# A change to a kernel

A Trainium2 kernel in raw Bass. Each change is traced through the code before it is run; then its result is given, and at the end why.

## The inputs

The reference program's inputs, by name, type and shape:

~~~text
x: float32 [8, 64, 224, 224]
L0_conv_W_id: float32 [64, 64, 3, 3]
L0_conv_b_id: float32 [64]
L0_conv_W_dl: float32 [64, 64]
L0_conv_b_dl: float32 [64]
L0_conv_W_al: float32 [64, 64]
L0_conv_b_al: float32 [64]
L0_conv_W1_low: float32 [4, 64]
L0_conv_W2_low: float32 [64, 4]
L0_conv_W_dh: float32 [192, 192]
L0_conv_b_dh: float32 [192]
L0_conv_W_ah: float32 [192, 192]
L0_conv_b_ah: float32 [192]
L0_conv_W1_high: float32 [12, 192]
L0_conv_W2_high: float32 [192, 12]
L0_conv_W_enc: float32 [64, 256, 3, 3]
L0_conv_b_enc: float32 [64]
~~~

## The kernel

This version passes the check below. Parts that the changes do not touch are left out, as marked.

~~~python
from collections import namedtuple
from contextlib import ExitStack
import numpy as np
import concourse.bass as bass
from concourse import mybir
ALU = mybir.AluOpType
ACT = mybir.ActivationFunctionType
AX = mybir.AxisListType
F32 = mybir.dt.float32
F16 = mybir.dt.float16
B, C, H, W = 8, 64, 224, 224
HW = H * W
G = 32
P = 128
HALF = H // 2
EPS = 1e-5
TAPS = 9
WP = W + 2
R = 8
# ... lines 20 to 26 stand in the diff
NSET = 6
VR = 2 * R
LB = B - 1
CR = 8
NCH = HALF // CR
PER = CR // 2
ER = 8
NE = H // ER
EH = ER + 2
CH = 4
NTILE = W // 4
# ... lines 38 to 42 left out
EN = ER * W // 2
D_EVEN_AT = 6952
# ... lines 45 to 50 left out
SX = CR * W
ROWS = HR * P
DEC_LO = [-0.07576571478927333, -0.02963552764599851, 0.49761866763201545, 0.8037387518059161,
          0.29785779560527736, -0.09921954357684722, -0.012603967262037833, 0.0322231006040427]
DEC_HI = [-0.0322231006040427, -0.012603967262037833, 0.09921954357684722, 0.29785779560527736,
          -0.8037387518059161, 0.49761866763201545, 0.02963552764599851, -0.07576571478927333]
MX = [0, 0, 6, 0, 0, 1, 1, 4, 5, 1, 3, 0, 0, 0, 3, 2]
MY = [0, 1, 0, 5, 2, 0, 2, 0, 0, 6, 0, 4, 6, 3, 5, 2]
NK = len(MX)
NF = 7
SUM_L = float(np.sum(DEC_LO) ** 3)
SUM_H = float(np.sum(DEC_LO) ** 2 * np.sum(DEC_HI))
NG = 2 * NF
NS1 = 2 * H + NG
SUBBAND = [1, 2, 3]
Programs = namedtuple("Programs", "sync tensor scalar vector gpsimd")
Link = namedtuple("Link", "cleared einv_ready b32_in act_rows dve_rows first_split emx emax_part emax_all spread_max sx stat_in unit")
Ahead = namedtuple("Ahead", "load weights_load dummies pads norms spread build normed high full split edges root partners sets spread_rows clear first_seed conv_first conv_rest")
def input_transform():
    at = np.array([[p ** k for p in NODES] + [1.0 if k == 3 else 0.0] for k in range(4)])
    g = np.array([[p ** k for k in range(3)] for p in NODES] + [[0.0, 0.0, 1.0]])
    system = np.array([at[m] * g[:, k] for m in range(4) for k in range(3)])
    wanted = np.array([[float(j == m + k) for j in range(NI)] for m in range(4) for k in range(3)])
    b = np.linalg.lstsq(system, wanted, rcond=None)[0]
    b[np.abs(b) < 1e-12] = 0.0
    b[5] /= STEP ** 3
    return b
def constants():
# ... lines 79 to 85 left out
    low, high = circulant(DEC_LO, 4) @ level2, circulant(DEC_HI, 4) @ level2
# ... lines 87 to 90 left out
    moved = np.concatenate([low.T @ basis.T, high.T @ basis.T], axis=1)
    fh = np.concatenate([low.T[:, :HR], moved[:, :NF], high.T[:, :HR], moved[:, NF:], low.T[:, HR:], high.T[:, HR:]], axis=1)
    fw = np.zeros((H, 2, NI, NTILE))
    bt = input_transform()
    for t in range(NTILE):
        for j in range(NI):
            if 0 <= 4 * t - 1 + j < W:
                fw[:, 0, :, t] += low[4 * t - 1 + j][:, None] * bt[:, j]
                fw[:, 1, :, t] += high[4 * t - 1 + j][:, None] * bt[:, j]
# ... lines 100 to 136 left out
def conv_preact(nc, t, out):
    x = t["x"]
    scratch = nc.dram_tensor("row_filtered", (2, HALF, H, P), F32, kind="Internal").ap()
    with ExitStack() as top:
        def sb(stack, name, shape, dt=F32):
            return stack.enter_context(nc.sbuf_tensor(name, shape, dt))
        def sem(stack, name):
            return stack.enter_context(nc.semaphore(name))
        ps = top.enter_context(nc.psum_tensor("ps", [P, 8, 512], F32))
        psum = [ps[:, i, :] for i in range(8)]
        partner = sb(top, "partner", [P, 3, P])
        mv_all = sb(top, "mv_all", [P, LB, 2])
        norm_all = sb(top, "norm_all", [P, B, 2])
        w_max = sb(top, "w_max", [P, 1])
        b_id = sb(top, "b_id", [P, 1])
        big = sb(top, "big", [P, 2 * ROWS])
        early, e_map = big[:, 0:2 * SX], big[:, 2 * SX:2 * ROWS]
        rows = [big[0:HALF, k * ROWS:k * ROWS + ROWS].rearrange("w (r s c) -> w r s c", r=HR, s=2) for k in range(2)]
        pool_of = sb(top, "pool_of", [P, C * W])
        e_max = sb(top, "e_max", [P, 4])
        einv = sb(top, "einv", [P, 1])
        emx = sb(top, "emx", [P, 7])
        unit = sb(top, "unit", [P, 1])
        shift = sb(top, "shift", [P, 4])
        rows_out = [sem(top, f"rows_out{k}") for k in range(2)]
        step_in = [sem(top, f"step_in{k}") for k in range(2)]
        with ExitStack() as mid:
            images, ahead = main(nc, x, t, out, ps, psum, sb, sem, top, pool_of, early, e_map, partner, mv_all, norm_all, w_max, unit)
            shared = [sb(mid, f"shared{k}", [P, NI * 3 * C]) for k in range(2)]
# ... lines 166 to 173 left out
            assert late + 4 * C <= ROWS
            xg = [pool_of[0:HALF, GS * g:GS * g + GS].rearrange("h (a c w) -> h a c w", a=2, c=CG) for g in range(NGR)]
            at = [0]
            def carve(lanes, n, dt, pattern, **sizes):
                v = pool_of[0:lanes, at[0]:at[0] + n]
                at[0] += n
                return (v if dt is F32 else v.bitcast(dt)).rearrange(pattern, **sizes)
            s_in = [carve(HALF, 2 * CH * P, F32, "w (h r e) -> w h r e", h=2, r=CH) for k in range(2)]
            scale_row = carve(P, C, F32, "p c -> p c")
            bias_row = carve(P, 2 * C, F32, "p (s c) -> p s c", s=2)
            halo_hl = carve(HALF, 2 * P, F16, "w (h k e) -> w h k e", h=2, k=2)
            assert at[0] <= 2 * GS
            fw = carve(HALF, 2 * 2 * VW, F16, "w (h b n) -> w h b n", h=2, b=2)
            assert at[0] <= 3 * GS
            s_hl = [carve(HALF, 2 * CH * P, F16, "w (h r k e) -> w h r k e", h=2, r=CH, k=2) for k in range(2)]
            in_second = at[0] - 2 * CH * P
            halo = pool_of[0:HALF, in_second:in_second + 2 * P].rearrange("w (h r e) -> w h r e", h=2, r=1)
            assert in_second + 2 * P <= 3 * GS <= at[0]
            inside = carve(P, 3 * NTILE, F16, "p (a b n) -> p a b n", a=3, b=2)
            spot = at[0]
            assert spot == D_EVEN_AT - 4 * MN and 3 * GS <= spot <= 4 * GS - 7 * C
            ab = carve(P, 4 * MN, F32, "p (k a n) -> p k a n", k=2, a=2)
            d_even = carve(P, 2 * EH * VW, F16, "p (b r s n) -> p b r s n", b=2, r=EH, s=2)
            bw = carve(P, 2 * C, F16, "p (i e) -> p i e", i=4)
            records7 = carve(P, NREC * 6, F32, "p (n k) -> p n k", k=6)
            assert at[0] <= SMALL_AT
# ... lines 200 to 208 left out
            sx = [early[:, SX // 2 * i:SX // 2 * i + SX // 2] for i in range(4)]
# ... lines 210 to 214 left out
            with ExitStack() as pre:
                u_sum = sb(pre, "u_sum", [HALF, 2, NG, C])
                mv = sb(pre, "mv", [HALF, C, 2])
# ... lines 218 to 222 left out
                c3 = {n: placed[n] if n in placed else sb(pre, n, list(t[n].shape)) for n in names}
                first = before_maps(nc, x, t, scratch, psum, sb, sem, rows, rows_out, step_in, xg, pool_of, spot, u_sum, mv, names, c3, partner, fw, halo, s_in,
                                    s_hl, halo_hl, shared, spare, w_max, b_id, scale_row, bias_row, norm_all, u32, b32, even,
                                    inside, e_max, einv, top, d_even, bw, link)
            maps = encoder(nc, x, t, scratch, rows[1], rows_out, step_in, ps, psum, sb, sem, top, weff, u32, b32, bn, b16, shift, inside, e_max, einv, b_id, early,
                           e_map, mv_all, fw, s_in, s_hl, halo_hl, d_even, ab, bw, records7, scale_row, bias_row, ahead, link)
# ... lines 229 to 260 left out
def shifted_rows(engine, v, bias_row):
    bias = bias_row[0:HALF, :, :].rearrange("w s c -> w (s c)").unsqueeze(1)
# ... lines 263 to 266 left out
def before_maps(nc, x, t, scratch, psum, sb, sem, rows, rows_out, step_in, xg, pool_of, spot, u_sum, mv, names, c3, partner, fw, halo, s_in,
# ... lines 268 to 270 left out
    with ExitStack() as s1:
# ... lines 272 to 277 left out
        root = sb(s1, "root", [P, 1])
# ... lines 279 to 288 left out
        diag = shared[1][0:C, 0:2 * C].rearrange("p (k c) -> p k c", k=2)
# ... lines 290 to 362 left out
        after = {"mean": 3, "variance": 9, "project": 15, "weigh": 23, "squeeze": 29, "excite": 33, "bias": 39,
                 "weights0": 45, "weights1": 49, "weights2": 53, "weights3": 57}
        stage_at = {n: s for s, n in after.items()}
        small, low_bank = psum[7], psum[6]
        def sync(sp):
            def load(k):
                wc, g = k // NGR, k % NGR
                for a, b, signal in ((0, 2, pair_in), (2, CG, group_in[0])) if k == 0 else ((0, CG, group_in[g]),):
                    for hc in range(2):
                        src = x[0, g * CG + a:g * CG + b, hc * HALF:hc * HALF + HALF, wc * HALF:wc * HALF + HALF]
                        sp.dma_start(xg[g][:, hc, a:b, :], src.rearrange("c h w -> h c w")).then_inc(signal, 16)
# ... lines 374 to 387 left out
            for s in range(2):
                sp.dma_start(w32[C * s:C * s + C, :, :], t["w_id"]).then_inc(w_in, 16)
# ... lines 390 to 423 left out
            for lane in (0, 32):
                sp.dma_start(b32[lane:lane + 6, :], brow.rearrange("a k y i e -> a (k y) (i e)")).then_inc(b32_in, 16)
# ... lines 426 to 431 left out
        def tensor(pe):
# ... lines 433 to 477 left out
            def bias():
# ... lines 479 to 545 left out
        def scalar(act):
            def excite():
# ... lines 548 to 551 left out
                act.activation(was_low, c3["wa_low"][:, :], ACT.Identity, scale=sg[0:C, 0:1]).then_inc(was_ready, 1)
                act.activation(bs[0:C, 0:1], c3["ba"][0:C, 0:1], ACT.Identity, scale=sg[0:C, 0:1]).then_inc(was_ready, 1)
# ... lines 554 to 558 left out
            def bias():
                act.wait_ge(sum_ready, 6)
                act.wait_ge(brow_zero, 1)
                for j, v in enumerate((-7 / 9, 14 / 9, 2 / 9, 28 / 27)):
                    act.activation(brow[:, 0, :, j, :], s_taps, ACT.Copy, scale=v).then_inc(brow_ready, 1)
                act.wait_ge(e_done, 1)
                for j, kx, v in ((0, 0, -1.0), (3, 2, -64 / 27)):
                    for n in range(2):
                        g = psum[6 + n][0:1, 0:CUT[n + 1] - CUT[n]].rearrange("p (y x e) -> p y x e", x=3, e=C)
                        act.activation(brow[:, 1, 2 * n:2 + n, j, :], g[:, :, kx, :], ACT.Copy, scale=v).then_inc(ends_ready, 1)
# ... lines 569 to 600 left out
        def vector(dve):
# ... lines 602 to 606 left out
            def spread(pairs):
# ... lines 608 to 622 left out
            def mean():
# ... lines 624 to 629 left out
                dve.tensor_tensor(dev[:, 0, :], dev[:, 0, :], mv[:, :, 1], ALU.add).then_inc(dev_ready, 1)
                step(dve.tensor_tensor_reduce(masked[:, 0, :], gm, c3["ident"][:, :], -1.0, 0.0, ALU.mult, ALU.add,
                                              neg_m[:, 0:1]))
            def variance():
# ... lines 634 to 636 left out
                dve.tensor_tensor_reduce(masked[:, 1, :], gvar.rearrange("p g a -> p (g a)"), c3["ident"][:, :],
                                         1.0, 0.0, ALU.mult, ALU.add, lane_var[:, 0:1]).then_inc(var_ready, 1)
            def second_project():
# ... lines 640 to 648 left out
                scale, shift = norm_all[:, 0, 0:1], norm_all[:, 0, 1:2]
# ... lines 650 to 665 left out
            def weigh():
# ... lines 667 to 672 left out
                dve.tensor_tensor(y[:, :], yd[:, :], yb[:, :], ALU.add).then_inc(y_ready, 1)
# ... lines 674 to 683 left out
            def bias():
# ... lines 685 to 771 left out
        def gpsimd(pool):
# ... lines 773 to 776 left out
            pool.tensor_tensor(root[:, :], lane_var[:, :], mhalf[:, :], ALU.pow).then_inc(root_ready, 1)
# ... lines 778 to 795 left out
def encoder(nc, x, t, scratch, rows_last, rows_out, step_in, ps, psum, sb, sem, top, weff, u32, b32, bn, b16, shift, inside, e_max, einv, b_id, early, e_map,
            mv_all,
            fw, s_in, s_hl, halo_hl, d_even, ab, bw, records, scale_row, bias_row, ahead, link):
    cleared, einv_ready, b32_in, act_rows, dve_rows, first_split, emx, _, _, spread_max, sx, stat_in, unit = link
    with ExitStack() as s4:
        d = [d_even, sb(s4, "d_odd", [P, 2, EH, 2, VW], F16)]
# ... lines 802 to 819 left out
        conv_done = sem(top, "conv_done")
# ... lines 821 to 827 left out
        map_done = sem(top, "map_done")
# ... lines 829 to 848 left out
        def part_of(n):
            v = e_map[:, n * EN:(n + 1) * EN] if n < NE else early[:, (n - NE) * EN:(n - NE + 1) * EN]
# ... lines 851 to 856 left out
        def sync(sp):
            def load(u):
                if u == HALF // CH - 1:
                    sp.wait_ge(rows_out[1], 80)
                sp.wait_ge(s_split, u - 3)
                for wc in range(2):
                    sp.dma_start(s_in[u % 2][:, wc, 0:rows_of(u), :].rearrange("w r e -> w (r e)"),
                                 scratch[wc, :, CH * u + 1:CH * u + 1 + rows_of(u), :].rearrange("w r e -> w (r e)"))\
                      .then_inc(step_in[u % 2], 16)
# ... lines 866 to 879 left out
            for u in (4, 5):
                load(u)
# ... lines 882 to 884 left out
            for step in range(NE):
                for i in range(CPS):
                    if i in (1, CPS - 1) and 2 * step + 6 + i // 2 // 3 < NU:
                        load(2 * step + 6 + i // 2 // 3)
                    if step:
                        load_stats(CPS * (step - 1) + 4 + i)
                if step < 3:
                    write(step + 1)
            sp.wait_ge(gen_done, tile_of(NE - 2, ER - 1))
            sp.wait_ge(aggregated, LB)
            ahead.weights_load(sp)
            for k in range(2):
# ... lines 897 to 902 stand in the diff
                if tile in (0, 1, 1 + CH):
                    pe.wait_ge(first_split, 1 + (tile + CH - 1) // CH)
                if tile == 1:
                    pe.wait_ge(act_rows, 5 * C // 2)
                    pe.wait_ge(dve_rows, 3 * C // 2)
                if k >= 3:
# ... lines 909 to 938 left out
            def conv(step, bank, pair):
                n = step % 2
                for place, i in enumerate(pair):
# ... lines 942 to 944 left out
                    for k, (a, b, sw, ky) in enumerate(pieces):
                        if step == 0 and place == 0 and k == 0:
                            pe.wait_ge(cleared, 3)
                            pe.wait_ge(weights_high, PAIRS.index(pair) + 1)
                        if step == 0 and place == 0 and k == 12:
                            pe.wait_ge(weights_low, PAIRS.index(pair) + 1)
# ... lines 951 to 964 left out
            for step in range(NE):
# ... lines 966 to 976 left out
                if step == NE - 1:
                    pe.wait_ge(pads_set, 1)
                    ahead.clear(pe, d[1][:, 0, 2, :, :].rearrange("p s w -> p (s w)"), range(4))
                    ahead.spread_rows(pe)
# ... lines 981 to 983 left out
                if step == NE - 2:
                    pe.wait_ge(aggregated, LB)
                    ahead.partners(pe)
# ... lines 987 to 989 left out
                conv(step, 6, (3, 4)).then_inc(conv_done, 1)
                if step:
                    pe.wait_ge(z_done, step)
                conv(step, 4, (0, 5)).then_inc(conv_done, 1)
            ahead.conv_first(pe)
            pe.wait_ge(ab_done, NE)
            pe.wait_ge(z_done, NE)
            ahead.conv_rest(pe)
        def scalar(act):
# ... lines 999 to 1007 left out
            def put(step):
# ... lines 1009 to 1012 left out
                for k in range(4):
                    ins = act.activation(o[:, k, :], z_of(step)[:, k, :], ACT.Identity, scale=e_max[:, k:k + 1], bias=b_id[:, 0:1])
                ins.then_inc(map_done, 1)
            def scale(step):
# ... lines 1017 to 1024 left out
                for k in (3, 1, 2):
                    ins = act.activation(side[:, k, :], ab[:, k % 2, 1, :], ACT.Identity, scale=2.0 ** k, bias=shift[:, k:k + 1])
                ins.then_inc(scaled, 1)
            def positive(step):
                act.wait_ge(z_done, step + 1)
                act.activation(side_of(step), z_of(step), ACT.Relu, scale=99.0).then_inc(pos_done, 1)
            def copy_second(step):
                act.wait_ge(conv_done, 2 * step + 1)
# ... lines 1033 to 1036 left out
                act.activation(ab[:, 1, :, :], ps[:, 5:7, MN:2 * MN], ACT.Identity, bias=shift[:, 0:1]).then_inc(second_copied, 1)
            def high_weights(g):
                act.activation(of_nodes(weff[0], g), of_nodes(u32, g), ACT.Identity, scale=einv[:, 0:1]).then_inc(weights_high, 1)
            def full_weights(g):
                act.activation(of_nodes(u32, g), of_nodes(u32, g), ACT.Identity, scale=einv[:, 0:1]).then_inc(weights_full, 1)
            def bias():
                act.wait_ge(cleared, 3)
                act.activation(bw[0:6, :, :].rearrange("p i e -> p (i e)"), b32[0:6, :], ACT.Identity, scale=einv[0:6, 0:1])
                act.activation(b16[32:38, :], b32[32:38, :], ACT.Identity, scale=einv[32:38, 0:1])
                act.activation(bn[0:38, :], b32[0:38, :], ACT.Identity, scale=einv[0:38, 0:1]).then_inc(bias_high, 1)
            def inner_bias():
                act.wait_ge(bias_summed, 1)
                for k, v in enumerate((1 / 2, 17 / 6, -13 / 18, 371 / 54)):
                    act.activation(shift[:, k:k + 1], psum[7][:, P:P + 1], ACT.Copy, scale=v * 9 / 14).then_inc(shift_set, 1)
            def between(tile):
                if tile == 2:
                    act.wait_ge(einv_ready, 1)
                if tile == 10:
                    bias()
                if tile in (2, 7, 13):
                    high_weights((2, 7, 13).index(tile))
                if tile in (6, 11, 15):
                    full_weights((6, 11, 15).index(tile))
                if tile in (4, 9):
                    split_hi((4, 9).index(tile) + 2)
# ... lines 1062 to 1064 left out
            for step in range(NE):
                m = (step + 1) % 2
                if step:
                    act.wait_ge(conv_done, 2 * step)
# ... lines 1069 to 1096 left out
                if step == 0:
                    split_hi(5)
                    for k in range(4):
                        act.activation(e_max[:, k:k + 1], emx[:, 6:7], ACT.Copy, scale=0.01 * STEP ** k).then_inc(e_max_set, 1)
                if step == NE - 1:
                    ahead.high(act, 1)
                    scale(step)
                    ahead.full(act, 1)
# ... lines 1105 to 1108 left out
            act.wait_ge(map_done, NE)
        def vector(dve):
# ... lines 1111 to 1115 left out
            def stat(j):
# ... lines 1117 to 1123 left out
                ins = dve.bn_stats(records[:, 2 * (k % CHN) + i, :], sx[k % 4][:, i * NT:i * NT + NT])
# ... lines 1125 to 1129 left out
            def pairs(step):
                dve.wait_ge(second_copied, step + 1)
                dve.tensor_tensor(ab[:, 0, :, :], ps[:, 5:7, 0:MN], ab[:, 1, :, :], ALU.add)
                ins = dve.tensor_tensor(ab[:, 1, :, :], ps[:, 5:7, 0:MN], ab[:, 1, :, :], ALU.subtract)
                ins.then_inc(ab_done, 1)
            def outer(step):
                dve.wait_ge(z_part, step + 1)
                dve.wait_ge(conv_done, 2 * step + 2)
                z = z_of(step)
                dve.tensor_tensor(z[:, 0, :], psum[4][:, 0:MN], z[:, 0, :], ALU.add)
                dve.tensor_tensor(z[:, 3, :], psum[4][:, MN:2 * MN], z[:, 3, :], ALU.add).then_inc(z_done, 1)
            ahead.dummies(dve)
            for k in range(FIRST):
                lo(k, 0, 1 + k)
            for step in range(NE):
                m = (step + 1) % 2
                if step and step + 1 < NE:
                    dve.wait_ge(conv_done, 2 * step)
# ... lines 1148 to 1157 left out
                if step == NE - 1:
                    outer(step - 1)
                    dve.wait_ge(conv_done, 2 * NE - 2)
                    dve.wait_ge(carried, NE - 1)
                    dve.wait_ge(stat_used, NCK)
                    ahead.spread(dve)
                    ahead.pads(dve)
                    ahead.build(dve)
                    ahead.split(dve, 0)
# ... lines 1167 to 1169 left out
                if step == NE - 2:
                    ahead.norms(dve)
# ... lines 1172 to 1175 left out
            ahead.split(dve, 1)
            outer(NE - 1)
        def gpsimd(pool):
# ... lines 1179 to 1195 left out
            def inner(step):
# ... lines 1197 to 1204 left out
                pool.tensor_tensor(z[:, 0, :], ab[:, 0, 0, :], ab[:, 0, 1, :], ALU.add)
                pool.wait_ge(scaled, step + 1)
                for k in (3, 1, 2):
                    ins = pool.tensor_tensor(z[:, k, :], side[:, k, :], ab[:, k % 2, 0, :], ALU.add)
                ins.then_inc(z_part, 1)
            def both_rows(step):
                pool.wait_ge(map_done, step + 1)
                if step % NB in MINIMAL:
                    rows = e_map[:, step * EN:(step + 1) * EN].rearrange("p (g q w) -> p g q w", g=2, q=2)
                    pool.tensor_tensor(rows[:, :, 1, :], rows[:, :, 1, :], rows[:, :, 0, :], ALU.add).then_inc(map_summed, 1)
            def leaky(step):
                pool.wait_ge(pos_done, step + 1)
                pool.tensor_tensor(z_of(step), z_of(step), side_of(step), ALU.add).then_inc(leaky_done, 1)
# ... lines 1218 to 1233 left out
            for step in range(NE):
# ... lines 1235 to 1250 left out
                if step == NE - 2:
                    pool.wait_ge(gen_done, tile_of(NE - 2, ER - 1))
                    pool.wait_ge(stat_used, NCK)
                    pool.wait_ge(leaky_done, step)
                    ahead.edges(pool)
                    ahead.root(pool)
                    ahead.sets(pool)
            inner(NE - 1)
            leaky(NE - 1)
            both_rows(NE - 2)
            both_rows(NE - 1)
        return Programs(sync, tensor, scalar, vector, gpsimd)
def main(nc, x, t, out, ps, psum, sb, sem, top, pool_of, early, e_map, partner, mv_all, norm_all, w_max, unit):
# ... lines 1264 to 1270 stand in the diff
            return tail[:, late[0] - n:late[0]]
        def f16_rows(v, rows):
            return v.bitcast(F16).rearrange("p (r w) -> p r w", r=rows)
        def pooled(at, n):
            return pool_of[:, at:at + n]
        def weights_of(v):
            return v.bitcast(F16).rearrange("p (h s k e) -> p h s k e", h=2, s=NSET, k=3)
        AT_HI0 = D_EVEN_AT
        AT_W0 = AT_HI0 + 3 * HI_N
# ... lines 1280 to 1303 stand in the diff
        small = [SMALL_AT]
        def tiny(n):
            small[0] += n
            assert small[0] <= C * W
            return pool_of[:, small[0] - n:small[0]]
        quad = tiny(8 * LB).rearrange("p (a j k) -> p a j k", a=4, k=2)
        gsum = tiny(2 * LB).rearrange("p (k j) -> p k j", k=2)
        gmean, gvar, half7, root = [tiny(LB) for _ in range(4)]
        dev, dev2 = [tiny(4 * LB).rearrange("p (a j) -> p a j", a=4) for _ in range(2)]
        newt = tiny(2 * LB).rearrange("p (k j) -> p k j", k=2)
        x_in = [sem(top, f"x_in{i}") for i in range(XS)]
        weights_in = sem(top, "weights_in")
# ... lines 1316 to 1326 left out
        sums_split = sem(top, "sums_split")
# ... lines 1328 to 1334 left out
        twice_ready = sem(top, "twice_ready")
        m1_done = sem(top, "m1_done")
        b_seeded = sem(top, "b_seeded")
# ... lines 1338 to 1341 left out
        stored = [sem(top, f"stored{i}") for i in range(2)]
        partners_done = sem(top, "partners_done5")
        chain = sem(top, "chain")
        var_ready = sem(top, "var_ready5")
        root_ready = sem(top, "root_ready5")
        normed = sem(top, "normed")
        sets_made = sem(top, "sets_made")
        rows_spread = sem(top, "rows_spread")
        building = sem(top, "building")
        built = sem(top, "built")
        TOP, BOTTOM = 0, NB - 1
        up, dn = slice(0, C), slice(C, P)
        ND, NW = B * len(DIRECT), B * len(MINIMAL)
        def direct(j):
            return divmod(j, len(DIRECT))[0], DIRECT[j % len(DIRECT)]
        def minimal(j):
            return divmod(j, len(MINIMAL))[0], MINIMAL[j % len(MINIMAL)]
        def place_d(j):
            return 2 * j - 1 if j else 0
        def place_w(j):
            return min(2 * j + 2, ND + NW - 1)
        def band_at(k):
            return minimal(k // 2 - 1 + k % 2) if k == ND + NW - 1 or k and k % 2 == 0 else direct((k + 1) // 2)
        def fill_of(i, b):
            if b == TOP:
                return 2 * i if i else 1
            return 2 * i + 3 if i < B - 1 else 2 * B
        def load(sp, k):
            if k >= ND + NW:
                return
            i, b = band_at(k)
            if k >= XS:
                sp.wait_ge(split_done, k - XS + 1)
            for s in (1, 0):
                lo_row, hi_row = 0, RH
                if b == TOP and s == 0:
                    lo_row = 1
                if b == BOTTOM and s == 1:
                    hi_row = RH - 1
                row0 = HALF * s + R * b - 1
                sp.dma_start(xs[k % XS][C * s:C * s + C, lo_row * W:hi_row * W],
                             x[i, :, row0 + lo_row:row0 + hi_row, :].rearrange("c h w -> c (h w)")).then_inc(x_in[k % XS], 16)
        def landed(engine, k):
# ... lines 1385 to 1391 stand in the diff
        def high(act, j):
            i, b = direct(j)
            k = place_d(j)
            landed(act, k)
            if b == TOP:
                act.wait_ge(filled, fill_of(i, b))
            if j >= 2:
                act.wait_ge(g_done, 2 * j - 2)
            act.activation(x_hi[j % 2][:, :, 1:1 + W], xs[k % XS].rearrange("p (r w) -> p r w", w=W), ACT.Identity,
                           scale=norm_all[:, i, 0:1], bias=norm_all[:, i, 1:2]).then_inc(hi_ready, 1)
        def full(act, j):
            i, b = direct(j)
            v = xs[place_d(j) % XS]
            act.activation(v, v, ACT.Identity, scale=norm_all[:, i, 0:1], bias=norm_all[:, i, 1:2]).then_inc(full_ready, 1)
        def split(dve, j):
            i, b = direct(j)
# ... lines 1408 to 1410 left out
            ins = dve.tensor_tensor(x_lo[p][:, :, 1:1 + W], xs[place_d(j) % XS].rearrange("p (r w) -> p r w", w=W),
                                    x_hi[p][:, :, 1:1 + W], ALU.subtract)
            if b == TOP:
# ... lines 1414 to 1416 left out
                ins = dve.memset(x_lo[p][up, 0, :], 0.0)
            ins.then_inc(split_done, 1)
        def seed_direct(act, j, g):
            i, b = direct(j)
            if j:
                act.wait_ge(g_read[g], j)
            act.activation(g_bank[g], e_rows[:, :, b, g, :, :].rearrange("p r q w -> p r (q w)"), ACT.Identity,
                           scale=lane(r_out, i), bias=lane(mean_r, i)).then_inc(g_seeded, 1)
        def first_seed(act):
# ... lines 1426 to 1428 left out
        def pads(dve):
            for p in range(2):
                for buf in (x_hi[p], x_lo[p]):
                    dve.memset(buf[:, :, 0:1], 0.0)
                    dve.memset(buf[:, :, WP - 1:WP], 0.0).then_inc(pads_set, 1)
        def dummies(dve):
            dve.memset(half7, -0.5).then_inc(dummies_set, 1)
        def norms(dve):
# ... lines 1437 to 1445 left out
            step(dve.tensor_reduce(gsum[:, 0, :], quad[:, :, :, 0].rearrange("p a j -> p j a"), AX.X, ALU.add))
# ... lines 1447 to 1451 left out
            step(dve.tensor_tensor(dev[:, :, :], dev2[:, :, :], quad[:, :, :, 1], ALU.add))
            step(dve.tensor_reduce(gsum[:, 1, :], dev[:, :, :].rearrange("p a j -> p j a"), AX.X, ALU.add))
            dve.tensor_scalar(gvar[:, :], gsum[:, 1, :], 0.25, EPS, ALU.mult, ALU.add).then_inc(var_ready, 1)
            dve.wait_ge(root_ready, 1)
            step(dve.tensor_tensor(newt[:, 0, :], root[:, :], root[:, :], ALU.mult))
            step(dve.tensor_tensor(newt[:, 1, :], newt[:, 0, :], gvar[:, :], ALU.mult))
            step(dve.tensor_scalar(newt[:, 0, :], newt[:, 1, :], -0.5, 1.5, ALU.mult, ALU.add))
            step(dve.tensor_tensor(norm_all[:, 1:B, 0], root[:, :], newt[:, 0, :], ALU.mult))
            step(dve.scalar_tensor_tensor(norm_all[:, 1:B, 1], gmean[:, :], -1.0, norm_all[:, 1:B, 0], ALU.mult, ALU.mult))
# ... lines 1461 to 1467 left out
            dve.tensor_scalar(mean_r2, mean_r, 2.0, None, ALU.mult)
            dve.tensor_scalar(v_half, v_one, 0.5, None, ALU.mult)
            dve.tensor_scalar(v_neg, v_one, -0.5, None, ALU.mult)
            dve.wait_ge(weights_in, 48)
            for i in range(B):
                ins = dve.tensor_scalar(diag[:, i, :], ident[0:C, :], r_out[0:C, i:i + 1], None, ALU.mult)
            ins.then_inc(normed, 1)
        def partners(pe):
# ... lines 1476 to 1479 left out
        def spread_rows(pe):
            pe.wait_ge(normed, 1)
            pe.matmul(psum[7][:, 0:B * C], unit[0:C, 0:1].broadcast_to((C, P)), diag.rearrange("p i e -> p (i e)"), start=True, stop=True)\
              .then_inc(rows_spread, 1)
        def spread(dve):
            dve.wait_ge(rows_spread, 1)
            dve.tensor_copy(r_rows.rearrange("p i e -> p (i e)"), psum[7][:, 0:B * C]).then_inc(building, 1)
        def sets(pool):
            count = [0]
            def step(ins):
                count[0] += 1
# ... lines 1491 to 1497 stand in the diff
            step(pool.tensor_tensor(of(4), of(3), of(1), ALU.subtract))
            step(pool.tensor_tensor(of(3), of(3), of(1), ALU.add))
            step(pool.tensor_scalar(of(4), of(4), 0.5, None, ALU.mult))
# ... lines 1501 to 1512 stand in the diff
                ins = dve.scalar_tensor_tensor(v[:, s, 1, :], ident, lane(a, i), v[:, s, 1, :], ALU.mult, ALU.add)
            ins.then_inc(building, 1)
            dve.wait_ge(building, n + 2)
            hi, lo = [wt[i % 2][:, k, 3 * h:3 * h + 3, :, :].rearrange("p s k e -> p (s k e)") for k in range(2)]
            w32 = v.rearrange("p s k e -> p (s k e)")
            dve.tensor_copy(hi, w32).then_inc(building, 1)
            dve.wait_ge(building, n + 3)
            dve.tensor_tensor(lo, w32, hi, ALU.subtract).then_inc(building, 1)
            dve.wait_ge(building, n + 4)
            dve.sem_inc(building, 1)
        def build(dve):
            for h in range(2):
                build_part(dve, 0, h)
        def clear(pe, data, banks):
            for k in banks:
                mm = pe.matmul(psum[k][:, 0:NT], data[:, 0:P], data[:, 0:NT], start=True, stop=True)
            mm.then_inc(banks_set, 1)
        def product(pe, i, s, v, rows_of, bank, last):
            for kx in range(3):
                for h, u in ((0, 0), (1, 0), (0, 1)):
                    for r in range(2):
                        lanes = slice(C * r, C * r + C)
                        for k in range(2):
                            mm = pe.matmul(psum[bank + r][C * k:C * k + C, 0:NT], wt[i % 2][lanes, h, s, kx, :],
                                           v[u][lanes, rows_of(k), kx:kx + W], start=False, stop=last and kx == 2 and u == 1, skip_group_check=True)
            return mm
        def row(pe, j, g, ky):
            i, b = direct(j)
            return product(pe, i, ky, (x_hi[j % 2], x_lo[j % 2]), lambda k: slice(4 * k + 2 * g + ky, 4 * k + 2 * g + ky + 2), 2 * g, ky == 2)
        def first_direct(pe, j):
            pe.wait_ge(split_done, place_d(j) + 1)
            pe.wait_ge(g_seeded, 2 * j + 1)
            if direct(j)[1] == TOP:
                pe.wait_ge(building, 10 * direct(j)[0] + 11)
# ... lines 1547 to 1557 left out
        def product_m2(pe, j):
            pe.wait_ge(sums_split, j + 1)
            pe.wait_ge(a_seeded, j + 1)
            sums_product(pe, j, 4, lambda k: slice(12 + 2 * k, 14 + 2 * k)).then_inc(m2_done, 1)
        def product_m1(pe, j):
            pe.wait_ge(twice_ready, j + 1)
            sums_product(pe, j, 3, lambda k: slice(8 + 2 * k, 10 + 2 * k)).then_inc(m1_done, 1)
        def product_m0(pe, j):
            pe.wait_ge(b_seeded, j + 1)
# ... lines 1567 to 1570 left out
        def conv_first(pe):
# ... lines 1572 to 1574 left out
        def conv_rest(pe):
            clear(pe, x_hi[0].rearrange("p r w -> p (r w)"), range(4, 8))
            last_direct(pe, 0)
        def edges(pool):
            pool.memset(xs[0][up, 0:W], 0.0).then_inc(filled, 1)
        def root_of(pool):
            pool.wait_ge(dummies_set, 1)
            pool.wait_ge(var_ready, 1)
            pool.tensor_tensor(root, gvar, half7, ALU.pow).then_inc(root_ready, 1)
        def sync(sp):
            def store(i, b, p):
                for s in range(2):
                    for k in range(2):
                        row0 = HALF * s + R * b + 4 * k
                        sp.dma_start(out[i, :, row0:row0 + 4, :].rearrange("c h w -> c (h w)"),
                                     stage[p][C * k:C * k + C, s, :, :].rearrange("c g n -> c (g n)")).then_inc(stored[p], 16)
            def store_direct(j):
                for g in range(2):
                    sp.wait_ge(g_read[g], j + 1)
                store(*direct(j), 0)
            def store_minimal(j):
# ... lines 1596 to 1609 stand in the diff
        def scalar(act):
            def diffs_high(j):
                i, b = minimal(j)
                act.wait_ge(diffs_ready, j + 1)
                if j:
                    act.wait_ge(odd_done, j)
                act.activation(v_hi[:, 0:R, 1:1 + W], xs[place_w(j) % XS][:, 0:R * W].rearrange("p (r w) -> p r w", w=W), ACT.Identity,
                               scale=norm_all[:, i, 0:1]).then_inc(diffs_hi, 1)
            def sums_high(j):
                i, b = minimal(j)
                act.wait_ge(sums_ready, j + 1)
                if j:
                    act.wait_ge(m1_done, j)
                act.activation(v_hi[:, R:VR, 1:1 + W], sums.rearrange("p (r w) -> p r w", w=W), ACT.Identity,
                               scale=norm_all[:, i, 0:1]).then_inc(sums_hi, 1)
            def double(j):
                i, b = minimal(j)
# ... lines 1627 to 1633 stand in the diff
                if j:
                    act.wait_ge(stored[1], 64 * j)
                act.activation(stage[1][:, :, :, 0:W], a_bank.rearrange("p r (g w) -> p r g w", g=2), ACT.Identity,
                               scale=lane(m_out, i)).then_inc(even_read, 1)
            def read_second(j):
                i, b = direct(j)
                if j:
                    act.wait_ge(stored[0], 64 * j)
                act.wait_ge(g_done, 2 * j + 2)
                act.activation(stage[0][:, :, 1, :], g_bank[1], ACT.Identity, scale=lane(m_out, i)).then_inc(g_read[1], 1)
            def seed_minimal(j):
# ... lines 1645 to 1647 left out
                act.activation(a_bank.rearrange("p r (g w) -> p r g w", g=2), e_rows[:, :, b, :, 0, :], ACT.Identity,
                               scale=lane(r_out, i), bias=lane(mean_r, i)).then_inc(a_seeded, 1)
            act.wait_ge(banks_set, 2)
            for q in range(-1, NW):
                if q >= 0:
                    diffs_high(q)
                if q >= 0 and q + 2 < ND:
                    high(act, q + 2)
                if q >= 0:
                    double(q)
                if q >= 0 and q + 2 < ND:
                    full(act, q + 2)
                if q + 2 < ND:
# ... lines 1661 to 1667 left out
                if q + 1 < ND:
                    read_second(q + 1)
                if q + 2 < ND:
                    seed_direct(act, q + 2, 1)
        def vector(dve):
            def neighbour_sums(j):
                i, b = minimal(j)
                k = place_w(j)
                if j:
                    dve.wait_ge(sums_split, j)
# ... lines 1678 to 1680 left out
                v = xs[k % XS].rearrange("p (r w) -> p r w", w=W)
                odd, even = v[:, 1:R:2, :], v[:, 2:R + 1:2, :]
                half = [sums[:, CH * W * h:CH * W * h + CH * W].rearrange("p (r w) -> p r w", w=W) for h in range(2)]
                dve.scalar_tensor_tensor(half[0], odd, lane(neg_two, i), even, ALU.add, ALU.add)
                dve.tensor_tensor(half[1], even, odd, ALU.subtract).then_inc(sums_ready, 1)
            def differences(j):
                v = xs[place_w(j) % XS]
                dve.wait_ge(sums_ready, j + 1)
                dve.tensor_tensor(v[:, 0:R * W], v[:, 0:R * W], v[:, 2 * W:RH * W], ALU.subtract).then_inc(diffs_ready, 1)
            def sums_low(j):
                i, b = minimal(j)
                dve.wait_ge(sums_hi, j + 1)
                dve.scalar_tensor_tensor(v_lo[:, R:VR, 1:1 + W], sums.rearrange("p (r w) -> p r w", w=W), norm_all[:, i, 0:1],
                                         v_hi[:, R:VR, 1:1 + W], ALU.mult, ALU.subtract).then_inc(sums_split, 1)
            def diffs_low(j):
                i, b = minimal(j)
                dve.wait_ge(diffs_hi, j + 1)
                dve.scalar_tensor_tensor(v_lo[:, 0:R, 1:1 + W], xs[place_w(j) % XS][:, 0:R * W].rearrange("p (r w) -> p r w", w=W),
                                         norm_all[:, i, 0:1], v_hi[:, 0:R, 1:1 + W], ALU.mult, ALU.subtract).then_inc(split_done, 1)
            def read_first(j):
                i, b = direct(j)
                if j:
                    dve.wait_ge(stored[0], 64 * j)
                dve.wait_ge(g_done, 2 * j + 1)
                dve.tensor_scalar(stage[0][:, :, 0, :], g_bank[0], lane(m_out, i), None, ALU.mult).then_inc(g_read[0], 1)
            def seed_odd(j):
                dve.wait_ge(m1_done, j + 1)
# ... lines 1708 to 1719 stand in the diff
            dve.wait_ge(banks_set, 2)
# ... lines 1721 to 1733 stand in the diff
                    split(dve, q + 2)
                if q >= 0:
                    seed_odd(q)
                if q + 1 < NW:
                    differences(q + 1)
                    sums_low(q + 1)
            odd_rows(NW - 1)
        def tensor(pe):
            pe.wait_ge(v_pads_set, 4)
            for q in range(NW):
                j = q + 1
                if j < ND:
                    first_direct(pe, j)
                product_m2(pe, q)
                if j < ND:
                    middle_direct(pe, j)
                product_m1(pe, q)
                if j < ND:
# ... lines 1752 to 1754 left out
        def gpsimd(pool):
# ... lines 1756 to 1758 left out
            def fill_top(i):
                k = place_d(len(DIRECT) * i)
                pool.wait_ge(split_done, k - XS + 1)
                pool.memset(xs[k % XS][up, 0:W], 0.0).then_inc(filled, 1)
            def fill_bottom(i):
                k = place_w(len(MINIMAL) * i + len(MINIMAL) - 1)
                pool.wait_ge(split_done, k - XS + 1)
                pool.tensor_copy(xs[k % XS][dn, (RH - 1) * W:RH * W], mean[dn, i:i + 1].broadcast_to((C, W))).then_inc(filled, 1)
            for i in range(B):
                if i + 1 < B:
                    fill_top(i + 1)
                fill_bottom(i)
        ahead = Ahead(load=load, weights_load=weights_load, dummies=dummies, pads=pads, norms=norms, spread=spread, build=build,
                      normed=lambda act: act.wait_ge(normed, 1), high=high, full=full, split=split, edges=edges, root=root_of, partners=partners,
                      sets=sets, spread_rows=spread_rows, clear=clear, first_seed=first_seed, conv_first=conv_first, conv_rest=conv_rest)
        return Programs(sync, tensor, scalar, vector, gpsimd), ahead
def kernel(**inputs):
    import concourse.bacc as bacc
    from concourse.bass_utils import run_bass_kernel_spmd
    a = {k.replace("L0_conv_", ""): np.asarray(v) for k, v in inputs.items()}
    r1 = C // 16
    def columns(low, high):
        m = np.zeros((96, 3), np.float32)
        m[:C, 0], m[:, 1], m[:, 2] = low, high[:96], high[96:]
        return m
    enc = a["W_enc"].transpose(1, 2, 3, 0).reshape(4 * C, TAPS * C)
    arrays = dict(
        constants(),
        x=a["x"],
        w_id=a["W_id"].transpose(1, 2, 3, 0).reshape(C, TAPS, C),
# ... lines 1789 to 1807 left out
    out = nc.dram_tensor("out", (B, C, H, W), F32, kind="ExternalOutput").ap()
# ... lines 1809 to 1811 left out
~~~

## The check

Each version is built for the chip and then run in the instruction-level simulator with its race detector on. The run must end, and the outputs must be finite and agree with the reference within bounds. A version can fail by a data race, a semaphore race, a deadlock, NaN or inf, wrong values, a read of memory that it has not written, or a refusal by the build. The simulator fills memory that was never written with NaN and refuses most reads of bytes that still belong to an earlier tile.

## Change 1, to the kernel above

~~~diff
--- before.py
+++ after.py
@@ -20,7 +20,7 @@
 NB = HALF // R
 RH = R + 2
 NT = 2 * W
-XS = 3
+XS = 4
 NREC = HALF // 2
 MINIMAL = (2, 4, 6, 8, 10, 12, 13)
 DIRECT = tuple(b for b in range(NB) if b not in MINIMAL)
@@ -897,6 +897,8 @@
                 ahead.load(sp, k)
             sp.wait_ge(conv_done, 2 * NE)
             ahead.load(sp, 2)
+            sp.wait_ge(map_done, NE)
+            ahead.load(sp, 3)
         def tensor(pe):
             def gen(tile, lhs):
                 k = tile if tile < FIRST else (tile - FIRST) % ER
@@ -1264,7 +1266,7 @@
     HI_N, V_N = RH * WP // 2, VR * WP // 2
     SET_N, TMP_N = NSET * 3 * C, NSET * 3 * C // 2
     with ExitStack() as s5:
-        tail = sb(s5, "tail", [P, RH * W + 4 * NT * 2 + V_N + SET_N + TMP_N])
+        tail = sb(s5, "tail", [P, RH * W + 4 * NT * 2 + V_N + SET_N + SET_N // 2])
         late = [0]
         def carve(n):
             late[0] += n
@@ -1280,24 +1282,23 @@
         AT_R = AT_W0 + SET_N
         AT_S = AT_R + B * C
         assert AT_S + 2 * CH * W <= SMALL_AT - NREC * 6
-        xs = [pooled(0, RH * W), pooled(RH * W, RH * W), carve(RH * W)]
-        base = pooled(2 * RH * W, SET_N).rearrange("p (s k e) -> p s k e", s=NSET, k=3)
-        twice = pooled(2 * RH * W + SET_N, 4 * W).rearrange("p (r n) -> p r n", r=2)
-        assert 2 * RH * W + SET_N + 4 * W <= D_EVEN_AT
+        xs = [pooled(0, RH * W), pooled(RH * W, RH * W), carve(RH * W), pooled(2 * RH * W, RH * W)]
+        assert 3 * RH * W <= D_EVEN_AT
         x_hi = [f16_rows(pooled(AT_HI0, HI_N), RH), f16_rows(pooled(AT_HI0 + 2 * HI_N, HI_N), RH)]
-        x_lo = [f16_rows(pooled(AT_HI0 + HI_N, HI_N), RH), f16_rows(early[:, RH * W:RH * W + HI_N], RH)]
+        x_lo = [f16_rows(pooled(AT_HI0 + HI_N, HI_N), RH), f16_rows(early[:, V_N:V_N + HI_N], RH)]
         sums = pooled(AT_S, 2 * CH * W)
-        first_made = sums[:, 0:TMP_N].rearrange("p (s k e) -> p s k e", s=NSET // 2, k=3)
+        made = sums[:, 0:TMP_N].rearrange("p (s k e) -> p s k e", s=NSET // 2, k=3)
         lanes_of = pooled(SMALL_AT - NREC * 6, C + 10 * B)
         ident = lanes_of[:, 0:C]
         inv, m_out, r_out, v_one, v_half, v_neg, neg_two, mean, mean_r, mean_r2 = [lanes_of[:, C + B * k:C + B * k + B] for k in range(10)]
-        diag = early[0:C, RH * W:RH * W + B * C].rearrange("p (i e) -> p i e", i=B)
+        diag = early[0:C, V_N:V_N + B * C].rearrange("p (i e) -> p i e", i=B)
         r_rows = pooled(AT_R, B * C).rearrange("p (i e) -> p i e", i=B)
         v_hi = f16_rows(early[:, 0:V_N], VR)
         stage = [carve(4 * NT).rearrange("p (s g n) -> p s g n", s=2, g=2) for k in range(2)]
         v_lo = f16_rows(carve(V_N), VR)
         wt = [weights_of(pooled(AT_W0, SET_N)), weights_of(carve(SET_N))]
-        made = carve(TMP_N).rearrange("p (s k e) -> p s k e", s=NSET // 2, k=3)
+        base = [v.rearrange("p (s k e) -> p s k e", s=NSET // 2, k=3) for v in (early[:, V_N + HI_N:V_N + HI_N + TMP_N], carve(TMP_N))]
+        twice = stage[1][:, :, :, W:NT]
         e_rows = e_map[:, 0:NE * EN].rearrange("p (r b g q w) -> p r b g q w", r=2, b=NB, g=2, q=2)
         g_bank = [ps[:, 2 * g:2 * g + 2, 0:NT] for g in range(2)]
         a_bank, b_bank = ps[:, 4:6, 0:NT], ps[:, 6:8, 0:NT]
@@ -1385,7 +1386,7 @@
             engine.wait_ge(x_in[k % XS], 32 * (k // XS) + 32)
         def weights_load(sp):
             for s in range(2):
-                sp.dma_start(base[C * s:C * s + C, 0:3, :, :].rearrange("p s k e -> p (s k) e"), t["w_id"]).then_inc(weights_in, 16)
+                sp.dma_start(base[0][C * s:C * s + C, :, :, :].rearrange("p s k e -> p (s k) e"), t["w_id"]).then_inc(weights_in, 16)
             sp.dma_start(ident, t["ident"]).then_inc(weights_in, 16)
         def lane(v, i):
             return v[:, i:i + 1]
@@ -1491,7 +1492,7 @@
                 ins.then_inc(sets_made, 1)
                 pool.wait_ge(sets_made, count[0])
             def of(s):
-                return base[:, s, :, :].rearrange("p k e -> p (k e)")
+                return base[s // 3][:, s % 3, :, :].rearrange("p k e -> p (k e)")
             pool.wait_ge(weights_in, 48)
             step(pool.tensor_scalar(of(5), of(2), -1.0, None, ALU.mult))
             step(pool.tensor_tensor(of(3), of(0), of(2), ALU.add))
@@ -1501,12 +1502,12 @@
             step(pool.tensor_scalar(of(3), of(3), 0.5, None, ALU.mult))
         def build_part(dve, i, h):
             n = 10 * i + 1 + 5 * h
-            v = made if i else first_made
+            v = made
             flat = v.rearrange("p s k e -> p (s k) e")
             if i == 0 and h == 0:
                 dve.wait_ge(sets_made, 6)
             dve.wait_ge(building, n)
-            dve.tensor_tensor(flat, base[:, 3 * h:3 * h + 3, :, :].rearrange("p s k e -> p (s k) e"),
+            dve.tensor_tensor(flat, base[h].rearrange("p s k e -> p (s k) e"),
                               r_rows[:, i, :].unsqueeze(1).broadcast_to((P, 9, C)), ALU.mult).then_inc(building, 1)
             dve.wait_ge(building, n + 1)
             for s, a in (((1, v_one),), ((0, v_half), (1, v_neg)))[h]:
@@ -1596,14 +1597,14 @@
                 sp.wait_ge(even_read, j + 1)
                 sp.wait_ge(odd_read, 2 * j + 2)
                 store(*minimal(j), 1)
-            load(sp, 3)
-            load(sp, 4)
+            load(sp, XS)
+            load(sp, XS + 1)
             for q in range(NW):
                 store_direct(q)
                 if q:
                     store_minimal(q - 1)
-                load(sp, 2 * q + 5)
-                load(sp, 2 * q + 6)
+                load(sp, 2 * q + XS + 2)
+                load(sp, 2 * q + XS + 3)
             store_minimal(NW - 1)
             for p in range(2):
                 sp.wait_ge(stored[p], 64 * ND)
@@ -1627,7 +1628,8 @@
                 act.wait_ge(m2_done, j + 1)
                 if j:
                     act.wait_ge(b_seeded, j)
-                act.activation(twice, a_bank, ACT.Identity, scale=-2.0, bias=lane(mean_r2, i)).then_inc(twice_ready, 1)
+                    act.wait_ge(stored[1], 64 * j)
+                act.activation(twice, a_bank.rearrange("p r (g w) -> p r g w", g=2), ACT.Identity, scale=-2.0, bias=lane(mean_r2, i)).then_inc(twice_ready, 1)
             def even_rows(j):
                 i, b = minimal(j)
                 act.wait_ge(even_done, j + 1)
@@ -1708,12 +1710,11 @@
                 dve.wait_ge(twice_ready, j + 1)
                 if j:
                     dve.wait_ge(odd_read, 2 * j)
-                dve.tensor_tensor(b_bank, a_bank, twice, ALU.add).then_inc(b_seeded, 1)
+                dve.tensor_tensor(b_bank.rearrange("p r (g w) -> p r g w", g=2), a_bank.rearrange("p r (g w) -> p r g w", g=2), twice, ALU.add).then_inc(b_seeded, 1)
             def odd_rows(j):
                 i, b = minimal(j)
                 dve.wait_ge(odd_done, j + 1)
-                if j:
-                    dve.wait_ge(stored[1], 64 * j)
+                dve.wait_ge(b_seeded, j + 1)
                 for r in range(2):
                     dve.scalar_tensor_tensor(stage[1][:, r, :, W:NT], b_bank[:, r, :].rearrange("p (g w) -> p g w", g=2), lane(m_out, i),
                                              e_rows[:, r, b, :, 1, :], ALU.mult, ALU.add).then_inc(odd_read, 1)
@@ -1721,13 +1722,14 @@
             for q in range(-1, NW):
                 if q > 0:
                     odd_rows(q - 1)
+                i, b = direct(q + 1) if q + 1 < ND else (B, 0)
+                if i + 1 < B and b in DIRECT[2:4]:
+                    dve.wait_ge(sums_split, q + 1)
+                    build_part(dve, i + 1, DIRECT.index(b) - 2)
                 if q + 1 < NW:
                     neighbour_sums(q + 1)
                 if q >= 0:
                     diffs_low(q)
-                i, b = direct(q + 1) if q + 1 < ND else (B, 0)
-                if i + 1 < B and b in DIRECT[2:4]:
-                    build_part(dve, i + 1, DIRECT.index(b) - 2)
                 if q + 1 < ND:
                     read_first(q + 1)
                 if q >= 0 and q + 2 < ND:
~~~

### Trace

1. Hunks in order.
- XS goes from 3 to 4.
- The encoder's sync waits `map_done` NE and then loads band 3.
- The tail size is respelled.
- xs[3] goes to pool_of. x_lo[1] and diag move to early[V_N:]. `made` becomes the old `first_made` bytes in sums. base splits into early and tail. twice becomes the odd half of stage[1].
- `weights_load`, `of` and `build_part` follow the new base.
- Load indices use XS.
- `double` waits on stored[1] and writes 4-D. `seed_odd` is reshaped, and `odd_rows` swaps the stored wait for b_seeded.
- build_part moves ahead of `neighbour_sums`, behind a sums_split wait.

2. Sizes in fp32 words: RH*W=2240, V_N=1808, HI_N=1130, SET_N=1152, TMP_N=576, NT=448. The tail before is 2240+3584+1808+1152+576=9360, and after it is the same. Carves: xs[2] 0..2240, stage 2240..5824, v_lo 5824..7632, wt[1] 7632..8784, base[1] 8784..9360. No growth.

3. Early holds 2*SX=3584 words. v_hi 0..1808, x_lo[1] 1808..2938, base[0] 2938..3514: disjoint and inside. diag, 1808..2320, shares x_lo[1]. `spread` waits rows_spread before `pads` on the same queue, so diag has been read.

4. Does the DMA into base[0] hit live statistics? It lies in sx[3], 2688..3584. Sync first does `sp.wait_ge(aggregated, LB)`, which follows the bn_stats reads. The old diag already reached 2752, in that quarter, after the same weights_in wait. The printed lines show no conflict; z_of and side_of are left out.

5. xs[3] is pool_of 4480..6720, below D_EVEN_AT 6952. The encoder's s_hl, inside and part of ab lie there. Band 3 waits conv_done 56 and map_done 28, so the generators and ab's readers have finished.

6. Loads: 0 to 3 ahead, 4 and 5 next, then at q=0 6 and 7, at q=1 8 and 9. None is skipped. Load 4 waits split_done 1. Splits occur as d0,d1,m0,d2,m1, matching k=0,1,2,3,4. At q=j-1 the loads wait 2j+1 and 2j+2, which diffs_low(j-1) and split(j+1) supply. Fills use k-XS+1 and adapt. The last band is 111, with the place formulas unchanged.

7. Can `double(j)` deadlock on stored[1] 64j? It needs store_minimal(j-1), issued after store_direct(j). read_first(j) and read_second(j) fall in iteration j-1, before double(j). odd_rows(j-1) opens vector iteration j and needs odd_done j, which is upstream of double(j). For j=0 there is no wait. At j=55, 3520 comes from 55 stores of four DMAs. No cycle in the printed lines.

8. odd_rows lost its stored wait. b_seeded j+1 follows twice_ready j+1, which follows stored[1] 64j, so the stage write stays ordered. b_seeded also ends the read of twice before it is overwritten. Scalar's even half, 0:W, is disjoint.

9. Operands: seed_odd has one PSUM input (a_bank), one SBUF input (twice) and an fp32 PSUM output. All are (2,2,224) per partition. twice merges r and g at step 448, while a_bank merges g and w. No violation appears.

10. `made` shares sums. At q=1 the build waits sums_split 2, meaning sums_low(1) is done, which itself waited sums_hi 2. neighbour_sums(2) comes later on the same engine, after the build's closing wait n+4. For wt reuse, odd_rows(q-1) waited odd_done q: at q=8 that covers minimal 0 to 7, so image 0's last, 6, is done. Closed.

11. base[1]: who owns tail 8784..9360 when `sets` writes it? `tail` belongs to s5, released when main returns; then shared0, shared1 and d_odd are allocated. VW follows from the carves: 2496+4*VW+2048+4*MN... needs correction, as ab comes after spot.

12. Corrected: 2048+64+128+256+4*VW+2048+168 = spot. MN is 224 (EN=896 in four planes), so spot=6952-896=6056 and VW=336, NI=6. shared takes 2*1152=2304 and d_odd 2*10*336=6720, together 9024. big (28672, taking HR=112), pool_of (14336) and the small top tensors (433) leave about 9807 words of the 53248 usable. Tail and d_odd must therefore share bytes. With a common start, d_odd is 2304..9024 and base[1] overlaps it in 8784..9024. Small extra tensors in mid would widen the overlap.

13. Those 240 words are the end of d_odd[:,1,9,:,:], the low half of its tenth row. NE-1=27 is odd, so step 27 uses d_odd. Formerly `made` there was first written for image 1, after the encoder; image 0 used `first_made` elsewhere. Now `sets` writes of(3..5) at pool step 26, after gen_done, stat_used and leaky_done 26.

14. Does a wait cover conv(27)? leaky_done 26 covers the convolution of step 25. Nothing in `sets` waits conv_done 56, and inner(27) comes afterwards on the same queue. conv(27) runs on TensorE meanwhile. Row 9 is image row 224 there, a zero border row unless `pieces` clips it. Those lines, and the clearing of the row, are left out. If the row is read, a Pool write and that access are unordered.

15. Weighing: loops, counts and twice close. The open access is `sets` writing base[1] over d_odd before the last convolution. The former separate `first_made` suggests these bytes were kept clear until then. If row 9 is used, the race detector would meet it before wrong values. If it is clipped, the version would pass. The forecast leans to a data race.

Verdict before the run: it fails with a data race (chance of passing: 42 in 100).

### Result

The version failed with a data race.

~~~text
RaceCondition: Single-core race (core 0)
READ(d_odd) without proper synchronization with prior op WRITE(tail) which is Pool instruction #336, but this READ is only synchronized with Pool instructions through #330.
Prior Instruction I-41283 :  PL TensorScalarPtr wait:S[sets_made]>=5 out=[dt.float32@tail_set+8784:[[9360, 128], [1, 192]]] in=[dt.float32@tail_set+8784:[[9360, 128], [1, 192]], 0.5] op0=AluOpType.mult reverse0=False op1=AluOpType.bypass reverse1=False apply_transpose=False is_tensor_scalar_addr=False is_scalar_tensor_tensor=False is_tensor_tensor_scan=False negate_second_output=False  update:S[sets_made]++1
Current Instruction I-13231 :  PE Matmult out=[dt.float32@ps_set+264704:[[4096, 64], [1, 224]]] in=[dt.float16@d_odd_set+11144:[[13440, 128], [672, 4], [1, 56]], dt.float16@shared0_set+1472:[[2304, 128], [1, 64]]] start_tensor_calc=False stop_tensor_calc=False tile_size=(128, 64) tile_position=(0, 64) 
~~~

## Trying a fix

Steps 11 to 14 found this. The failing READ is TensorE's, of `d_odd`, rows 6 to 9; the prior WRITE is Pool #336, the last step of `sets`, at `tail` 8784. The repair must keep `of(3)` to `of(5)` outside `d_odd` until the last convolution, since `build` needs them earlier.

~~~diff
--- before.py
+++ after.py
@@ -1299,4 +1299,5 @@
         wt = [weights_of(pooled(AT_W0, SET_N)), weights_of(carve(SET_N))]
         base = [v.rearrange("p (s k e) -> p s k e", s=NSET // 2, k=3) for v in (early[:, V_N + HI_N:V_N + HI_N + TMP_N], carve(TMP_N))]
+        first_base = pooled(2 * RH * W + TMP_N, TMP_N).rearrange("p (s k e) -> p s k e", s=NSET // 2, k=3)
         twice = stage[1][:, :, :, W:NT]
         e_rows = e_map[:, 0:NE * EN].rearrange("p (r b g q w) -> p r b g q w", r=2, b=NB, g=2, q=2)
@@ -1372,4 +1373,6 @@
                 return
             i, b = band_at(k)
+            if k == XS - 1:
+                sp.wait_ge(sets_made, 7)
             if k >= XS:
                 sp.wait_ge(split_done, k - XS + 1)
@@ -1493,5 +1496,5 @@
                 pool.wait_ge(sets_made, count[0])
             def of(s):
-                return base[s // 3][:, s % 3, :, :].rearrange("p k e -> p (k e)")
+                return (base[0], first_base)[s // 3][:, s % 3, :, :].rearrange("p k e -> p (k e)")
             pool.wait_ge(weights_in, 48)
             step(pool.tensor_scalar(of(5), of(2), -1.0, None, ALU.mult))
@@ -1508,5 +1511,6 @@
                 dve.wait_ge(sets_made, 6)
             dve.wait_ge(building, n)
-            dve.tensor_tensor(flat, base[h].rearrange("p s k e -> p (s k) e"),
+            source = base[h] if i or h == 0 else first_base
+            dve.tensor_tensor(flat, source.rearrange("p s k e -> p (s k) e"),
                               r_rows[:, i, :].unsqueeze(1).broadcast_to((P, 9, C)), ALU.mult).then_inc(building, 1)
             dve.wait_ge(building, n + 1)
@@ -1720,4 +1724,6 @@
                                              e_rows[:, r, b, :, 1, :], ALU.mult, ALU.add).then_inc(odd_read, 1)
             dve.wait_ge(banks_set, 2)
+            dve.tensor_copy(base[1], first_base).then_inc(sets_made, 1)
+            dve.wait_ge(sets_made, 7)
             for q in range(-1, NW):
                 if q > 0:
~~~

`sets` writes pool_of 5056 to 5632 again, as in the passing version, and image 0 builds from there. VectorE copies the half into `base[1]` after `banks_set` 2, which follows the last convolution, and band 3 waits for `sets_made` 7. No wait before the copy needs band 3, and no space is added. The risks are a small left-out tensor above `d_odd`, and a second fault in the moved `base[0]` or `twice` that this race hid. Chance of passing: 77 in 100.

The patched version passed the check.

The pass confirms that no access of `d_odd` now meets `sets`, and that the moved `base[0]` and `twice` hid no second fault the check finds; the patched version was not run on a chip. The patch cures the fault. Band 3 now also waits for a copy on VectorE. `of(5)`, at 9168..9360, lay above `d_odd`; only `of(3)` and 48 words of `of(4)` shared its bytes.

## Why change 1 failed

The rule is that a first write into reused bytes must be ordered after every access, read or write, that the previous phase makes to them. The Trainium skill says that engines synchronize only through semaphores. Before the change `base` lay wholly in `pool_of`, and the `made` bytes in `tail` served from image 1 on, behind `banks_set` 2.

A chip would be harmed: these are the same SBUF bytes, so the matmul can take weights as row data.

The trace in hindsight. The forecast was right, and by the real cause. Steps 12 to 14 decided it: the sum that puts `d_odd` at 2304..9024 is correct, and so is the missing wait on `conv_done` 56.

Step 14 left open whether `pieces` clips row 9, whose lines are left out; the message shows the row is read. The common start assumed in step 12 is not printed, but the reported overlap of `tail` and `d_odd` fits it. Step 4 rested partly on the left-out `z_of` and `side_of`; the pass of the patched version shows no fault there in the simulator.

To carry over. When a change makes a buffer serve earlier than before, compute which tensors of the previous phase share its bytes, and check that the first early write is ordered, directly or through other waits, after their last accesses. Here that takes the convolutions counted by `conv_done` 56, not only those behind `leaky_done` 26.
